# Layer-0 operand splitting extended to every chunk, with the partial-sum rectify moved from ScalarE to GpSimd and the chunk schedule re-spaced

A Trainium2 kernel in raw Bass, reviewed for correctness before it was run.

## The reference

~~~python
import numpy as np
import jax
import jax.numpy as jnp
def _softmax(x, axis=-1):
    return jax.nn.softmax(x, axis=axis)
def _gelu(x):
    return jax.nn.gelu(x, approximate=True)
def _silu(x):
    return jax.nn.silu(x)
def _sigmoid(x):
    return jax.nn.sigmoid(x)
def _layernorm(x, axis=-1, eps=1e-05):
    m = jnp.mean(x, axis=axis, keepdims=True)
    v = jnp.var(x, axis=axis, keepdims=True)
    return (x - m) / jnp.sqrt(v + eps)
def _scatter_add(tgt, idx, src, axis=0):
    return tgt.at[idx].add(src)
def _segment_sum(src, seg, n):
    return jax.ops.segment_sum(src, seg, n)
kernel_name = 'mk_dlrm_tower_d1_rec_r8_890407'
def setup_inputs(seed: int=0):
    np.random.seed(seed)
    _w = jnp.asarray
    def _rec_inputs():
        import jax
        import jax.numpy as jnp
        _tk = jax.random.key(seed)
        dense_ctx = jax.random.normal(jax.random.fold_in(_tk, 190), (512, 16), jnp.float32)
        ids = jnp.stack([jax.random.randint(jax.random.fold_in(_tk, 200 + f), (512,), 0, v, jnp.int32) for f, v in enumerate([1250, 125000, 125000, 125000, 12500, 12500, 1250, 1250, 125000, 12500, 12500, 125000, 12500, 1000, 125000, 1000, 12500, 125000, 1000, 12500, 1000, 1000, 1000, 1000, 1250, 1000, 1250, 1000, 1000, 1000, 1250, 1250])], axis=1)
        tbl_0 = 0.05 * jax.random.normal(jax.random.fold_in(_tk, 500 + 0), (1250, 32), jnp.float32)
        tbl_1 = 0.05 * jax.random.normal(jax.random.fold_in(_tk, 500 + 1), (125000, 32), jnp.float32)
        tbl_2 = 0.05 * jax.random.normal(jax.random.fold_in(_tk, 500 + 2), (125000, 32), jnp.float32)
        tbl_3 = 0.05 * jax.random.normal(jax.random.fold_in(_tk, 500 + 3), (125000, 32), jnp.float32)
        tbl_4 = 0.05 * jax.random.normal(jax.random.fold_in(_tk, 500 + 4), (12500, 32), jnp.float32)
        tbl_5 = 0.05 * jax.random.normal(jax.random.fold_in(_tk, 500 + 5), (12500, 32), jnp.float32)
        tbl_6 = 0.05 * jax.random.normal(jax.random.fold_in(_tk, 500 + 6), (1250, 32), jnp.float32)
        tbl_7 = 0.05 * jax.random.normal(jax.random.fold_in(_tk, 500 + 7), (1250, 32), jnp.float32)
        tbl_8 = 0.05 * jax.random.normal(jax.random.fold_in(_tk, 500 + 8), (125000, 32), jnp.float32)
        tbl_9 = 0.05 * jax.random.normal(jax.random.fold_in(_tk, 500 + 9), (12500, 32), jnp.float32)
        tbl_10 = 0.05 * jax.random.normal(jax.random.fold_in(_tk, 500 + 10), (12500, 32), jnp.float32)
        tbl_11 = 0.05 * jax.random.normal(jax.random.fold_in(_tk, 500 + 11), (125000, 32), jnp.float32)
        tbl_12 = 0.05 * jax.random.normal(jax.random.fold_in(_tk, 500 + 12), (12500, 32), jnp.float32)
        tbl_13 = 0.05 * jax.random.normal(jax.random.fold_in(_tk, 500 + 13), (1000, 32), jnp.float32)
        tbl_14 = 0.05 * jax.random.normal(jax.random.fold_in(_tk, 500 + 14), (125000, 32), jnp.float32)
        tbl_15 = 0.05 * jax.random.normal(jax.random.fold_in(_tk, 500 + 15), (1000, 32), jnp.float32)
        tbl_16 = 0.05 * jax.random.normal(jax.random.fold_in(_tk, 500 + 16), (12500, 32), jnp.float32)
        tbl_17 = 0.05 * jax.random.normal(jax.random.fold_in(_tk, 500 + 17), (125000, 32), jnp.float32)
        tbl_18 = 0.05 * jax.random.normal(jax.random.fold_in(_tk, 500 + 18), (1000, 32), jnp.float32)
        tbl_19 = 0.05 * jax.random.normal(jax.random.fold_in(_tk, 500 + 19), (12500, 32), jnp.float32)
        tbl_20 = 0.05 * jax.random.normal(jax.random.fold_in(_tk, 500 + 20), (1000, 32), jnp.float32)
        tbl_21 = 0.05 * jax.random.normal(jax.random.fold_in(_tk, 500 + 21), (1000, 32), jnp.float32)
        tbl_22 = 0.05 * jax.random.normal(jax.random.fold_in(_tk, 500 + 22), (1000, 32), jnp.float32)
        tbl_23 = 0.05 * jax.random.normal(jax.random.fold_in(_tk, 500 + 23), (1000, 32), jnp.float32)
        tbl_24 = 0.05 * jax.random.normal(jax.random.fold_in(_tk, 500 + 24), (1250, 32), jnp.float32)
        tbl_25 = 0.05 * jax.random.normal(jax.random.fold_in(_tk, 500 + 25), (1000, 32), jnp.float32)
        tbl_26 = 0.05 * jax.random.normal(jax.random.fold_in(_tk, 500 + 26), (1250, 32), jnp.float32)
        tbl_27 = 0.05 * jax.random.normal(jax.random.fold_in(_tk, 500 + 27), (1000, 32), jnp.float32)
        tbl_28 = 0.05 * jax.random.normal(jax.random.fold_in(_tk, 500 + 28), (1000, 32), jnp.float32)
        tbl_29 = 0.05 * jax.random.normal(jax.random.fold_in(_tk, 500 + 29), (1000, 32), jnp.float32)
        tbl_30 = 0.05 * jax.random.normal(jax.random.fold_in(_tk, 500 + 30), (1250, 32), jnp.float32)
        tbl_31 = 0.05 * jax.random.normal(jax.random.fold_in(_tk, 500 + 31), (1250, 32), jnp.float32)
        _rk = jax.random.fold_in(_tk, 7)
        W_top1 = 0.0606339 * jax.random.normal(jax.random.fold_in(_tk, 801), (272, 512), jnp.float32)
        W_top2 = 0.0441942 * jax.random.normal(jax.random.fold_in(_tk, 802), (512, 256), jnp.float32)
        W_top3 = 0.0625 * jax.random.normal(jax.random.fold_in(_tk, 803), (256, 1), jnp.float32)
        b_top1 = jnp.zeros((512,), jnp.float32)
        b_top2 = jnp.zeros((256,), jnp.float32)
        return (dense_ctx, ids, tbl_0, tbl_1, tbl_2, tbl_3, tbl_4, tbl_5, tbl_6, tbl_7, tbl_8, tbl_9, tbl_10, tbl_11, tbl_12, tbl_13, tbl_14, tbl_15, tbl_16, tbl_17, tbl_18, tbl_19, tbl_20, tbl_21, tbl_22, tbl_23, tbl_24, tbl_25, tbl_26, tbl_27, tbl_28, tbl_29, tbl_30, tbl_31, W_top1, b_top1, W_top2, b_top2, W_top3)
    dense_ctx, ids, tbl_0, tbl_1, tbl_2, tbl_3, tbl_4, tbl_5, tbl_6, tbl_7, tbl_8, tbl_9, tbl_10, tbl_11, tbl_12, tbl_13, tbl_14, tbl_15, tbl_16, tbl_17, tbl_18, tbl_19, tbl_20, tbl_21, tbl_22, tbl_23, tbl_24, tbl_25, tbl_26, tbl_27, tbl_28, tbl_29, tbl_30, tbl_31, W_top1, b_top1, W_top2, b_top2, W_top3 = _rec_inputs()
    def _L0_rec_setup():
        import jax, jax.numpy as jnp
        import numpy as np
        B, F, D = (512, 32, 32)
        LAYER_SIZE = [128, 128]
        def _cin_forward(inputs, filters):
            x0 = inputs
            prev = inputs
            outs = []
            for W in filters:
                z = jnp.einsum('bhd,bmd->bhmd', x0, prev)
                b, h, m, d = z.shape
                z = z.reshape(b, h * m, d)
                cur = jnp.einsum('bpd,pn->bnd', z, W[0])
                cur = jax.nn.relu(cur)
                prev = cur
                outs.append(cur)
            result = jnp.concatenate(outs, axis=1)
            return jnp.sum(result, axis=-1)
        key = jax.random.key(seed)
        k1, k2, k3 = jax.random.split(key, 3)
        inputs = jax.random.normal(k1, (B, F, D), dtype=jnp.float32)
        field_nums = [F] + LAYER_SIZE
        filter_0 = jax.random.normal(k2, (1, field_nums[0] * field_nums[0], field_nums[1]), dtype=jnp.float32) * 0.05
        filter_1 = jax.random.normal(k3, (1, field_nums[0] * field_nums[1], field_nums[2]), dtype=jnp.float32) * 0.05
        return {'inputs': inputs, 'filter_0': filter_0, 'filter_1': filter_1}
    _L0_rec_all = _L0_rec_setup()
    _L0_rec_in = {k: v for k, v in _L0_rec_all.items() if k in ('filter_0', 'filter_1')}
    del _L0_rec_all
    return {'dense_ctx': dense_ctx, 'ids': ids, 'tbl_0': tbl_0, 'tbl_1': tbl_1, 'tbl_2': tbl_2, 'tbl_3': tbl_3, 'tbl_4': tbl_4, 'tbl_5': tbl_5, 'tbl_6': tbl_6, 'tbl_7': tbl_7, 'tbl_8': tbl_8, 'tbl_9': tbl_9, 'tbl_10': tbl_10, 'tbl_11': tbl_11, 'tbl_12': tbl_12, 'tbl_13': tbl_13, 'tbl_14': tbl_14, 'tbl_15': tbl_15, 'tbl_16': tbl_16, 'tbl_17': tbl_17, 'tbl_18': tbl_18, 'tbl_19': tbl_19, 'tbl_20': tbl_20, 'tbl_21': tbl_21, 'tbl_22': tbl_22, 'tbl_23': tbl_23, 'tbl_24': tbl_24, 'tbl_25': tbl_25, 'tbl_26': tbl_26, 'tbl_27': tbl_27, 'tbl_28': tbl_28, 'tbl_29': tbl_29, 'tbl_30': tbl_30, 'tbl_31': tbl_31, 'W_top1': W_top1, 'b_top1': b_top1, 'W_top2': W_top2, 'b_top2': b_top2, 'W_top3': W_top3, 'L0_rec_filter_0': _L0_rec_in['filter_0'], 'L0_rec_filter_1': _L0_rec_in['filter_1']}
def reference(dense_ctx, ids, tbl_0, tbl_1, tbl_2, tbl_3, tbl_4, tbl_5, tbl_6, tbl_7, tbl_8, tbl_9, tbl_10, tbl_11, tbl_12, tbl_13, tbl_14, tbl_15, tbl_16, tbl_17, tbl_18, tbl_19, tbl_20, tbl_21, tbl_22, tbl_23, tbl_24, tbl_25, tbl_26, tbl_27, tbl_28, tbl_29, tbl_30, tbl_31, W_top1, b_top1, W_top2, b_top2, W_top3, L0_rec_filter_0, L0_rec_filter_1):
    import jax
    import jax.numpy as jnp
    def _L0_rec_ref(inputs, filter_0, filter_1):
        import jax, jax.numpy as jnp
        import numpy as np
        B, F, D = (512, 32, 32)
        LAYER_SIZE = [128, 128]
        def _cin_forward(inputs, filters):
            x0 = inputs
            prev = inputs
            outs = []
            for W in filters:
                z = jnp.einsum('bhd,bmd->bhmd', x0, prev)
                b, h, m, d = z.shape
                z = z.reshape(b, h * m, d)
                cur = jnp.einsum('bpd,pn->bnd', z, W[0])
                cur = jax.nn.relu(cur)
                prev = cur
                outs.append(cur)
            result = jnp.concatenate(outs, axis=1)
            return jnp.sum(result, axis=-1)
        return _cin_forward(inputs, (filter_0, filter_1))
    e = jnp.stack([tbl_0[ids[:, 0]], tbl_1[ids[:, 1]], tbl_2[ids[:, 2]], tbl_3[ids[:, 3]], tbl_4[ids[:, 4]], tbl_5[ids[:, 5]], tbl_6[ids[:, 6]], tbl_7[ids[:, 7]], tbl_8[ids[:, 8]], tbl_9[ids[:, 9]], tbl_10[ids[:, 10]], tbl_11[ids[:, 11]], tbl_12[ids[:, 12]], tbl_13[ids[:, 13]], tbl_14[ids[:, 14]], tbl_15[ids[:, 15]], tbl_16[ids[:, 16]], tbl_17[ids[:, 17]], tbl_18[ids[:, 18]], tbl_19[ids[:, 19]], tbl_20[ids[:, 20]], tbl_21[ids[:, 21]], tbl_22[ids[:, 22]], tbl_23[ids[:, 23]], tbl_24[ids[:, 24]], tbl_25[ids[:, 25]], tbl_26[ids[:, 26]], tbl_27[ids[:, 27]], tbl_28[ids[:, 28]], tbl_29[ids[:, 29]], tbl_30[ids[:, 30]], tbl_31[ids[:, 31]]], axis=1)
    z = _L0_rec_ref(e, L0_rec_filter_0, L0_rec_filter_1)
    z = z.reshape(z.shape[0], -1)
    h = jnp.concatenate([z, dense_ctx], axis=1)
    h = jnp.maximum(h @ W_top1 + b_top1, 0.0)
    h = jnp.maximum(h @ W_top2 + b_top2, 0.0)
    y = h @ W_top3
    return y
_drawn_inputs = setup_inputs
def setup_inputs(seed=0):
    import zlib
    import numpy as np
    out = dict(_drawn_inputs(seed))
    spreads = {'b_top1': (0.0, 0.432), 'b_top2': (0.0, 0.423)}
    factors = {'tbl_0': 5.844,
     'tbl_1': 6.294,
     'tbl_2': 5.84,
     'tbl_3': 6.175,
     'tbl_4': 5.98,
     'tbl_5': 5.976,
     'tbl_6': 6.192,
     'tbl_7': 6.382,
     'tbl_8': 5.933,
     'tbl_9': 6.174,
     'tbl_10': 5.99,
     'tbl_11': 6.07,
     'tbl_12': 6.333,
     'tbl_13': 6.006,
     'tbl_14': 6.258,
     'tbl_15': 5.945,
     'tbl_16': 5.934,
     'tbl_17': 6.024,
     'tbl_18': 5.974,
     'tbl_19': 5.743,
     'tbl_20': 5.589,
     'tbl_21': 6.279,
     'tbl_22': 6.007,
     'tbl_23': 6.174,
     'tbl_24': 6.567,
     'tbl_25': 6.182,
     'tbl_26': 5.928,
     'tbl_27': 5.877,
     'tbl_28': 6.042,
     'tbl_29': 6.025,
     'tbl_30': 6.646,
     'tbl_31': 5.858,
     'L0_rec_filter_1': 8.0}
    for name, (base, spread) in spreads.items():
        noise = np.random.default_rng([zlib.crc32(name.encode()), seed]).standard_normal(out[name].shape)
        drawn = base * np.exp(spread * noise) if base else spread * noise
        out[name] = jnp.asarray(drawn.astype(out[name].dtype))
    for name, factor in factors.items():
        out[name] = (out[name] * factor).astype(out[name].dtype)
    return out
~~~

## The kernel before

This version passed the check below.

Parts that the change does not touch are left out, as marked.

~~~python
from contextlib import ExitStack
import numpy as np
import concourse.bass as bass
from concourse import mybir
F32 = mybir.dt.float32
F32R = mybir.dt.float32r
I32 = mybir.dt.int32
U32 = mybir.dt.uint32
ALU = mybir.AluOpType
ACT = mybir.ActivationFunctionType
AX = mybir.AxisListType
B, F, D, N, DENSE = 512, 32, 32, 128, 16
TOP1, TOP2 = 512, 256
STACK = 64 + DENSE + 1
TOP_LOADS = 6
P = 128
BT = P // D
GB = 16
DT = P // GB
TILES = B // BT
TG = 4
GROUPS = TILES // TG
COLS = TG * P
KP = 5
SH = P // F
BANK = 512
HB = BANK // N
NK = F // HB
RING = 6
SLOTS = 3
BUFS = 3
LASTK = KP - 1
WHOLE = 1
SPLIT = KP - WHOLE
WARM_UP = 10
FIRST_ROWS = SLOTS * TG
PICKS = {"first": 0, 0: 1, 1: 2, 2: 3, 3: 4, 4: 5}
PICK_ORDER = (4, 0, 1, 2, 3)
W1_LOADS = 4
ACT_BANKS = ((0, 1, 3, 5, 6),) * TG
DVE_BANKS = tuple(tuple(k for k in range(NK) if k not in a) for a in ACT_BANKS)
FOLD = 6
HALVES = 2
def signals(banks, g, u, k):
    if k < 0:
        g, u, k = (g, u - 1, k + NK) if u else (g.plus(-1), TG - 1, k + NK)
    return g.times(sum(map(len, banks)), sum(map(len, banks[:u])) + sum(x <= k for x in banks[u]))
class Group:
    def __init__(self, i, r):
        self.i, self.r = (i if 0 <= r < SLOTS else i + r // SLOTS), r % SLOTS
    def plus(self, n):
        return Group(self.i, self.r + n)
    def times(self, k, add=0):
        return self.i * (SLOTS * k) + (self.r * k + add)
    def uses(self, k):
        return self.i * k + k
def wait(engine, semaphore, value):
    if not isinstance(value, int) or value > 0:
        engine.wait_ge(semaphore, value)
def over_groups(engine, body):
    body(Group(0, 0), 0)
    body(Group(0, 1), 1)
    loops = (GROUPS - 2) // SLOTS - 1
    with engine.Fori(0, loops) as i:
        for r in range(2, 2 + SLOTS):
            body(Group(i, r), None)
    for g in range(2 + SLOTS * loops, GROUPS):
        body(Group(g // SLOTS, g % SLOTS), g)
LAST = Group((GROUPS - 1) // SLOTS, (GROUPS - 1) % SLOTS)
def tower(nc, ids, bounds, copy_of, ones_of_b, picks, table, dense_x, dense_w, w0a, w0b, w1, wt1, wt2, bt2, wt3, y):
    ctx = ExitStack()
    with ctx:
        def sb(name, shape, dt=F32):
            return ctx.enter_context(nc.sbuf_tensor(name, shape, dt))
        def sem(name):
            return ctx.enter_context(nc.semaphore(name))
        et = nc.dram_tensor("et_scratch", [2 * F, B * D], F32, kind="Internal").ap()
        ids_sb = sb("ids_sb", [P, TILES], I32)
        idf = sb("idf", [P, TILES])
        neg = sb("neg", [P, TILES])
        bounds_sb = sb("bounds_sb", [P, 3])
        rows = sb("rows", [P, TILES + TG], U32)
        rows_now = sb("rows_now", [P, SLOTS, TG], U32)
        gat = sb("gat", [P, SLOTS, TG * D])
        es = sb("es", [P, SLOTS, TG, F])
        first = sb("first", [P, COLS])
        second = sb("second", [P, KP, COLS])
        z = sb("z", [P, KP, COLS])
        z_hi = sb("z_hi", [P, KP, COLS], F32R)
        z_lo = sb("z_lo", [P, KP, COLS], F32R)
        copy_sb = sb("copy_sb", [P, 2])
        picks_sb = sb("picks_sb", [P, BT, 2, P + P // 2])
        c_both = sb("c_both", [P, SLOTS, 2 * COLS], F32R)
        w0_sum = sb("w0_sum", [P, KP, N])
        w0_hi = sb("w0_hi", [P, KP, N], F32R)
# ... lines 96 to 98 left out
        prod = sb("prod", [P, BUFS, F // 2, N, 2])
        csum = sb("csum", [P, SLOTS, N, TG])
        c1_parts = sb("c1_parts", [P, N, TG])
        c1 = sb("c1", [P, SLOTS, N])
        ones_b = sb("ones_b", [P, GB])
        h0 = sb("h0", [P, B])
# ... lines 105 to 128 left out
        ps_y = ctx.enter_context(nc.psum_tensor("ps_y", [P, RING, BANK], F32))
        ps_c = ctx.enter_context(nc.psum_tensor("ps_c", [P, COLS], F32))
        ps_h1 = ctx.enter_context(nc.psum_tensor("ps_h1", [P, B], F32))
# ... lines 132 to 148 left out
        sp_passed = sem("sp_passed")
        gathered = [sem(f"gathered{s}") for s in range(SLOTS)]
        et_written = sem("et_written")
        pairs_in = [sem(f"pairs_in{k}") for k in range(KP)]
# ... lines 153 to 165 left out
        folded = sem("folded")
        reduced = sem("reduced")
        parts_rectified = sem("parts_rectified")
        c1_ready = sem("c1_ready")
        h1_done = sem("h1_done")
        end_rectified = sem("end_rectified")
# ... lines 172 to 186 left out
        def before(g, u, n=1):
            return (g, u - n) if u >= n else (g.plus(-1), u + TG - n)
        def bank_of(g, u, k):
            return (NK * (TG * g.r + u) + k) % RING
# ... lines 191 to 194 left out
        def _(sp):
# ... lines 196 to 213 left out
            def pairs(g, following=False):
# ... lines 215 to 217 left out
                if following:
                    stage(g.plus(1))
                for copy in range(2):
                    here = et[copy * F:(copy + 1) * F, bass.ds(cols, COLS)].rearrange("f (b c) -> b f c", b=BT)
                    sp.dma_start(here, gat[:, g.r, :]).then_inc(et_written, 16)
                sp.wait_ge(et_written, g.times(32))
                sp.sem_inc(sp_passed, 1)
                wait(sp, z_ready, g.times(KP))
                sp.sem_inc(sp_passed, 1)
                row = B * D
                lead = et[0:1, bass.ds(cols, COLS)]
                def shifted(rows_on, step):
                    return bass.AP(tensor=lead.tensor, offset=lead.offset + rows_on * row,
                                   ap=[[row, F], [step, SH], [1, COLS]])
                sp.dma_start(first[:, :], shifted(0, 0)).then_inc(pairs_in[0], 16)
                for k in range(KP):
                    sp.dma_start(second[:, k, :], shifted(SH * k, row if k < LASTK else 0)).then_inc(pairs_in[k], 16)
            for g in range(1, SLOTS):
                pairs(Group(0, g))
            sp.wait_ge(rows_step, 10)
            sp.wait_ge(rows_past, 1)
            stage(Group(0, SLOTS))
            sp.dma_start(wt1_sb[:, :, :], wt1[0:2 * P, :].rearrange("(k p) n -> p k n", p=P)).then_inc(top_in, 16)
            sp.dma_start(dense_w_sb[:, :], dense_w).then_inc(top_in, 16)
            sp.dma_start(wt2_sb[:, :, :], wt2.rearrange("(k p) n -> p k n", p=P)).then_inc(top_in, 16)
            sp.dma_start(wt3_sb[:, :], wt3).then_inc(top_in, 16)
            sp.dma_start(bt2_sb[:, :], bt2).then_inc(top_in, 16)
            sp.dma_start(dense_x_sb[:, :], dense_x).then_inc(top_in, 16)
            def body(g, number):
                if number is None or number + SLOTS < GROUPS:
                    pairs(g.plus(SLOTS), number is None or number + SLOTS + 1 < GROUPS)
            over_groups(sp, body)
            sp.wait_ge(act_top, 3)
            sp.dma_start(y, y_sb[:, :]).then_inc(y_out, 16)
            sp.wait_ge(y_out, 16)
        @block.gpsimd
        def _(pool):
            def gather(g, tiles):
                if 0 in tiles:
                    pool.wait_ge(es_ready, g.times(1, 1 - SLOTS))
                    wait(pool, et_written, g.times(32, -32 * SLOTS))
                    pool.wait_ge(rows_staged, g.times(16, 16 * (1 - SLOTS)))
                    pool.sem_inc(pool_passed, 1)
                for u in tiles:
                    pool.indirect_dma_start(
                        out=gat[:, g.r, u * D:(u + 1) * D], out_offset=None, in_=table,
                        in_offset=bass.IndirectOffsetOnAxis(ap=rows_now[:, g.r, u:u + 1], axis=0),
                    ).then_inc(gathered[g.r], 16)
            def split_z(g, k):
                pool.wait_ge(z_hi_ready, g.times(SPLIT, k + 1 - WHOLE))
                wait(pool, l0_done, g.times(1))
                nc.gpsimd.tensor_tensor(z_lo[:, k, :], z[:, k, :], z_hi[:, k, :].bitcast(F32),
                                        ALU.subtract).then_inc(z_lo_ready, 1)
            def multiply(g, k):
                pool.wait_ge(pairs_in[k], g.times(32 if k == 0 else 16))
                if k < WHOLE:
                    wait(pool, l0_done, g.times(1))
                else:
                    wait(pool, z_lo_ready, g.times(SPLIT, k + 1 - KP))
                nc.gpsimd.tensor_tensor(z[:, k, :], first[:, :], second[:, k, :], ALU.mult).then_inc(z_ready, 1)
            def fold(g, u):
                last_bank = 2 * FOLD // HB - 1
                pool.wait_ge(act_scaled, signals(ACT_BANKS, g, u, last_bank))
                pool.wait_ge(dve_scaled, signals(DVE_BANKS, g, u, last_bank))
                buf = buffer_of(g, u)
                low, high = prod[:, buf, 0:FOLD // 2, :, :], prod[:, buf, FOLD // 2:FOLD, :, :]
                nc.gpsimd.tensor_tensor(high, high, low, ALU.add).then_inc(folded, 1)
            nc.gpsimd.memset(picks_sb[:, :, :, :], 0.0).then_inc(picks_zeroed, 1)
            pool.wait_ge(rows_step, 5)
            for n in range(FIRST_ROWS):
                pool.indirect_dma_start(
                    out=gat[:, n // TG, n % TG * D:(n % TG + 1) * D], out_offset=None, in_=table,
                    in_offset=bass.IndirectOffsetOnAxis(ap=rows[:, n:n + 1], axis=0),
                ).then_inc(gathered[n // TG], 16)
            Z_AT_FIRST = {0: ((1, 0), (1, 1), (1, 2)), 1: ((1, 3), (1, 4)), 3: ((2, 0),)}
            Z_LO_AT_FIRST = {1: (1,), 2: (2, 3, 4)}
            Z_AT = {0: ((1, 1), (1, 2), (1, 3)), 1: ((1, 4),), 3: ((2, 0),)}
            Z_LO_AT = {1: (1, 2), 2: (3, 4)}
            def body(g, number):
                more = number is None or number + 1 < GROUPS
                for u in range(TG):
                    products = (Z_AT_FIRST if number == 0 else Z_AT).get(u, ())
                    splits = (Z_LO_AT_FIRST if number == 0 else Z_LO_AT).get(u, ()) if more else ()
                    for n in range(max(len(products), len(splits))):
                        if n < len(products) and (number is None or number + products[n][0] < GROUPS):
                            multiply(g.plus(products[n][0]), products[n][1])
                        if n < len(splits):
                            split_z(g.plus(1), splits[n])
                    if u >= 2 and (number is None or number + SLOTS < GROUPS):
                        gather(g.plus(SLOTS), ((0,), (1, 2, 3))[u - 2])
                    fold(g, u)
                    if number == GROUPS - 1 and u < 3:
                        low, whole, high, rounded = remainders[u]
                        pool.wait_ge(top_hi_ready, rounded)
                        nc.gpsimd.tensor_tensor(low, whole, high.bitcast(F32), ALU.subtract).then_inc(top_lo_ready, 1)
            remainders = ((wt1_lo[:, :, :], wt1_sb[:, :, :], wt1_hi[:, :, :], 1), (wt2_lo, wt2_sb[:, :, :], wt2_hi, 4),
                          (h0_lo[:, :], h0[:, :], h0_hi[:, :], 5))
            over_groups(pool, body)
            pool.wait_ge(h1_ready, 1)
            pool.wait_ge(h1_hi_ready, 1)
            nc.gpsimd.tensor_tensor(h1_lo[:, early], h1[:, early], h1_hi[:, early].bitcast(F32),
                                    ALU.subtract).then_inc(h1_lo_ready, 1)
        @block.scalar
        def _(act):
            def split_z(g, k):
                act.wait_ge(z_ready, g.times(KP, k + 1))
                wait(act, l0_done, g.times(1))
                nc.scalar.activation(z_hi[:, k, :], z[:, k, :], ACT.Copy,
                                     scale=copy_sb[:, 0:1] if k == LASTK else 1.0).then_inc(z_hi_ready, 1)
            def rectify_first(tiles, hi_ready):
                act.wait_ge(l0_done, 1)
                cols = slice(tiles.start * P, tiles.stop * P)
                nc.scalar.activation(c_hi[:, 0, cols], ps_c[:, cols], ACT.Relu).then_inc(hi_ready, 1)
            def rectify_hi(g):
                act.wait_ge(l0_done, g.times(1, 1))
                if not isinstance(g.i, int) or g.i > 0:
                    act.wait_ge(h0_done, g.times(1, 1 - SLOTS))
                nc.scalar.activation(c_hi[:, g.r, :], ps_c[:, :], ACT.Relu).then_inc(c_hi_ready, 1)
            def rectify_parts(g):
                act.wait_ge(reduced, g.times(TG * HALVES, TG * HALVES))
                wait(act, c1_ready, g.times(1))
                nc.scalar.activation(c1_parts[:, :, :], csum[:, g.r, :, :], ACT.Relu).then_inc(parts_rectified, 1)
            def round_top(out, whole):
                nc.scalar.activation(out, whole, ACT.Copy).then_inc(top_hi_ready, 1)
            def rectify_end(u):
                act.wait_ge(reduced, LAST.times(TG * HALVES, (u + 1) * HALVES))
                nc.scalar.activation(c1_end[:, u, :], csum[:, LAST.r, :, u], ACT.Relu).then_inc(end_rectified, 1)
            def scale(g, u, k):
                if k == ACT_BANKS[u][0]:
                    if u == 0:
                        act.wait_ge(es_ready, g.times(1, 1))
                    wait(act, reduced, g.times(TG * HALVES, (u + 1 - BUFS) * HALVES))
                act.wait_ge(y_ready, g.times(TG * NK, u * NK + k + 1))
                for j in range(HB):
                    h = HB * k + j
                    last = nc.scalar.activation(prod[:, buffer_of(g, u), h // 2, :, h % 2],
                                                ps_y[:, bank_of(g, u, k), j * N:(j + 1) * N], ACT.Copy,
                                                scale=es[:, g.r, u, h:h + 1])
                last.then_inc(act_scaled, 1)
            def round_w1(banks):
                for k in banks:
                    act.wait_ge(w1_in[k * W1_LOADS // NK], 16)
                    nc.scalar.activation(w1_hi[:, k * HB:(k + 1) * HB, :], w1_raw[:, k * HB:(k + 1) * HB, :],
                                         ACT.Copy).then_inc(w1_hi_ready, 1)
            round_w1((0, 1))
            act.wait_ge(picked, 1)
            nc.scalar.activation(first[:, :], ps_y[:, PICKS["first"], :], ACT.Copy).then_inc(first_copied, 1)
            act.wait_ge(w0_in, 48)
            act.wait_ge(z_ready, 1)
            nc.scalar.activation(z_hi[:, LASTK, :], z[:, LASTK, :], ACT.Copy, scale=copy_sb[:, 0:1]).then_inc(z_hi_ready, SPLIT)
            round_w1((2, 3, 4, 5))
            rectify_first(slice(0, 1), first_c_hi)
            rectify_first(slice(1, TG), c_hi_ready)
            round_w1((6, 7))
            def body(g, number):
                more = number is None or number + 1 < GROUPS
                for u in range(TG):
                    for k in range(NK):
                        if number == 0 and (u, k) == (2, 0):
                            act.wait_ge(w1_lo_ready, NK)
                        if k in ACT_BANKS[u]:
                            scale(g, u, k)
                        for (n, chunk), at in (Z_HI_AT_FIRST if number == 0 else Z_HI_AT).items():
                            if at == (u, k) and (number is None or number + n < GROUPS):
                                split_z(g.plus(n), chunk)
                        if (u, k) == (1, 6) and number != 0:
                            rectify_parts(g.plus(-1))
                        if number == GROUPS - 1 and (u, k) == (0, 4):
                            act.wait_ge(top_in, TOP_LOADS * 16)
                            act.wait_ge(l0_done, GROUPS)
                            round_top(wt1_hi[:, :, :], wt1_sb[:, :, :])
                        if number == GROUPS - 1 and (u, k) == (0, 7):
                            round_top(dense_x_r[:, :], dense_x_sb[:, :])
                        if number == GROUPS - 1 and (u, k) == (1, 2):
                            round_top(dense_w_r[:, :], dense_w_sb[:, :])
                        if number == GROUPS - 1 and (u, k) == (1, 4):
                            round_top(wt2_hi, wt2_sb[:, :, :])
                        if number == GROUPS - 1 and (u, k) == (2, 1):
                            act.wait_ge(h0_done, GROUPS)
                            round_top(h0_hi[:, :], h0[:, :])
                        if number == GROUPS - 1 and (u, k) in ((2, 7), (3, 5)):
                            rectify_end(u - 2)
                        if more and (u, k) == (3, 1):
                            rectify_hi(g.plus(1))
            Z_HI_AT_FIRST = {(1, 1): (0, 5), (1, 2): (0, 7), (1, 3): (1, 1), (1, 4): (1, 5)}
            Z_HI_AT = {(1, 1): (0, 3), (1, 2): (0, 5), (1, 3): (1, 0), (1, 4): (1, 5)}
            over_groups(act, body)
            act.wait_ge(h1_done, GROUPS - 1)
            nc.scalar.activation(h1_hi[:, early], ps_h1[:, early], ACT.Copy).then_inc(h1_hi_ready, 1)
            nc.scalar.activation(h1[:, early], ps_h1[:, early], ACT.Copy).then_inc(h1_ready, 1)
            rectify_end(2)
            rectify_end(3)
            act.wait_ge(h1_done, GROUPS)
            nc.scalar.activation(h1_hi[:, late], ps_h1[:, late], ACT.Copy).then_inc(h1_hi_ready, 1)
            for j in range(TOP1 // P):
                act.wait_ge(mm_top, j + 1)
                nc.scalar.activation(a1_hi[:, j, :], ps_a1[j], ACT.Relu).then_inc(a1_hi_ready, 1)
            for j in range(TOP2 // P):
                act.wait_ge(mm_top, 5 + j)
                nc.scalar.activation(a2[:, j, :], ps_a2[j], ACT.Relu, bias=bt2_sb[:, j:j + 1]).then_inc(act_top, 1)
            act.wait_ge(mm_top, 7)
            nc.scalar.activation(y_sb[:, :], ps_out[0:1, :], ACT.Copy).then_inc(act_top, 1)
        @block.vector
        def _(dve):
            nc.vector.memset(rows[:, TILES:TILES + TG], 0).then_inc(rows_past, 1)
            dve.wait_ge(ids_in, 32)
            for part, at in ((slice(0, FIRST_ROWS), 0), (slice(FIRST_ROWS, TILES), 5)):
                nc.vector.tensor_copy(idf[:, part], ids_sb[:, part]).then_inc(rows_step, 1)
                dve.wait_ge(rows_step, at + 1)
                nc.vector.tensor_scalar(neg[:, part], idf[:, part], 0.0, bounds_sb[:, 1:2], ALU.is_lt,
                                        ALU.mult).then_inc(rows_step, 1)
                dve.wait_ge(rows_step, at + 2)
                nc.vector.tensor_tensor(idf[:, part], idf[:, part], neg[:, part], ALU.add).then_inc(rows_step, 1)
                dve.wait_ge(rows_step, at + 3)
                nc.vector.tensor_scalar(neg[:, part], idf[:, part], 0.0, bounds_sb[:, 0:1], ALU.max,
                                        ALU.min).then_inc(rows_step, 1)
                dve.wait_ge(rows_step, at + 4)
                nc.vector.tensor_scalar(rows[:, part], neg[:, part], bounds_sb[:, 2:3], None, ALU.add).then_inc(rows_step, 1)
            dve.wait_ge(w0_in, 48)
            nc.vector.tensor_tensor(w0_sum[:, :, :], w0a_sb, w0b_sb, ALU.add).then_inc(w0_step, 1)
            dve.wait_ge(w0_step, 1)
            nc.vector.tensor_copy(w0_hi[:, :, :], w0_sum[:, :, :]).then_inc(w0_step, 1)
            dve.wait_ge(w0_step, 2)
            nc.vector.tensor_tensor(w0_lo[:, 0:LASTK, :], w0_sum[:, 0:LASTK, :], w0_hi[:, 0:LASTK, :].bitcast(F32),
                                    ALU.subtract).then_inc(w_ready, 1)
            nc.vector.scalar_tensor_tensor(out=w0_lo[:, LASTK, :], in0=w0_hi[:, LASTK, :].bitcast(F32), scalar=copy_sb[:, 1:2],
                                           in1=w0_sum[:, LASTK, :], op0=ALU.mult, op1=ALU.add).then_inc(w_ready, 1)
            def turn(g):
                dve.wait_ge(gathered[g.r], g.uses(16 * TG))
                nc.vector.transpose(es[:, g.r, :, :], gat[:, g.r, :].rearrange("p (u o d) -> p o u d", u=TG, d=DT)).then_inc(es_ready, 1)
            def multiply_picked(k, place):
                dve.wait_ge(picked, place)
                nc.vector.tensor_tensor(z[:, k, :], first[:, :], ps_y[:, PICKS[k], :], ALU.mult).then_inc(z_ready, 1)
            def rest_first(tiles, lo_ready):
                dve.wait_ge(first_c_hi, 1)
                dve.wait_ge(c_hi_ready, 1)
                cols = slice(tiles.start * P, tiles.stop * P)
                nc.vector.scalar_tensor_tensor(out=c_lo[:, 0, cols], in0=ps_c[:, cols], scalar=0.0,
                                               in1=c_hi[:, 0, cols].bitcast(F32),
                                               op0=ALU.max, op1=ALU.subtract).then_inc(lo_ready, 1)
            def rest_c(g):
                dve.wait_ge(c_hi_ready, g.times(1, 1))
                nc.vector.scalar_tensor_tensor(out=c_lo[:, g.r, :], in0=ps_c[:, :], scalar=0.0, in1=c_hi[:, g.r, :].bitcast(F32),
                                               op0=ALU.max, op1=ALU.subtract).then_inc(c_lo_ready, 1)
            def sum_h0(g):
                dve.wait_ge(c_lo_ready, g.times(1, 1))
# ... lines 464 to 467 left out
            def scale(g, u, k):
                if k == DVE_BANKS[u][0]:
                    if u == 0:
                        dve.wait_ge(es_ready, g.times(1, 1))
                    wait(dve, reduced, g.times(TG * HALVES, (u + 1 - BUFS) * HALVES))
                dve.wait_ge(y_ready, g.times(TG * NK, u * NK + k + 1))
                fields = slice(HB * k, HB * (k + 1))
# ... lines 475 to 480 left out
            def reduce(g, u, half):
                if half == 0:
                    dve.wait_ge(folded, g.times(TG, u + 1))
                    dve.wait_ge(act_scaled, signals(ACT_BANKS, g, u, NK - 1))
                    dve.wait_ge(dve_scaled, signals(DVE_BANKS, g, u, NK - 1))
                maps = slice(half * N // HALVES, (half + 1) * N // HALVES)
                nc.vector.tensor_reduce(csum[:, g.r, maps, u], prod[:, buffer_of(g, u), FOLD // 2:F // 2, maps, :].rearrange("p a n t -> p n a t"),
                                        AX.XY, ALU.add).then_inc(reduced, 1)
            def add_parts(g):
                dve.wait_ge(parts_rectified, g.times(1, 1))
                nc.vector.tensor_reduce(c1[:, g.r, :], c1_parts[:, :, :], AX.X, ALU.add).then_inc(c1_ready, 1)
            def rest_w1(k):
                dve.wait_ge(w1_hi_ready, k + 1)
# ... lines 494 to 515 left out
            def body(g, number):
                more = number is None or number + 1 < GROUPS
                for u in range(TG):
                    for k in range(NK):
# ... lines 520 to 530 left out
                        if (u, k) == (2, 4) and number != 0:
                            add_parts(g.plus(-1))
                        if k == 6 and closing:
                            reduce(g, 2, 1)
# ... lines 535 to 544 left out
                        if more and (u, k) == (2, 3):
                            turn(g.plus(1))
                        if more and (u, k) == (3, 3):
                            rest_c(g.plus(1))
            over_groups(dve, body)
            for half in range(HALVES):
                reduce(LAST, TG - 1, half)
            dve.wait_ge(h1_hi_ready, 2)
            nc.vector.tensor_tensor(h1_lo[:, late], ps_h1[:, late], h1_hi[:, late].bitcast(F32),
                                    ALU.subtract).then_inc(last_h1_lo, 1)
            for j in range(TOP1 // P):
                dve.wait_ge(a1_hi_ready, j + 1)
                nc.vector.scalar_tensor_tensor(out=a1_lo[:, j, :], in0=ps_a1[j], scalar=0.0, in1=a1_hi[:, j, :].bitcast(F32),
                                               op0=ALU.max, op1=ALU.subtract).then_inc(a1_lo_ready, 1)
        @block.tensor
        def _(pe):
            def layer0(g, k, number=None):
                if k == 0:
                    wait(pe, c_lo_ready, g.times(1))
                if k < WHOLE or (number == 0 and k < LASTK):
                    if number == 0:
                        pe.wait_ge(z_ready, PICK_ORDER.index(k) + 1)
                    else:
                        pe.wait_ge(z_ready, g.times(KP, k + 1))
                    nc.tensor.matmul(ps_c[:, :], w0_sum[:, k, :], z[:, k, :].rearrange("p (b o d) -> p o b d", b=GB, d=DT),
                                     start=(k == 0), stop=False)
                    return
                pe.wait_ge(z_lo_ready, g.times(SPLIT, k + 1 - WHOLE))
                high, low = (x[:, k, :].rearrange("p (b o d) -> p o b d", b=GB, d=DT) for x in (z_hi, z_lo))
                if k == LASTK:
                    nc.tensor.matmul(ps_c[:, :], w0_lo[:, k, :], low, start=False, stop=True).then_inc(l0_done, 1)
                    return
                nc.tensor.matmul(ps_c[:, :], w0_hi[:, k, :], high, start=(k == 0), stop=False)
                nc.tensor.matmul(ps_c[:, :], w0_lo[:, k, :], high, start=False, stop=False)
                nc.tensor.matmul(ps_c[:, :], w0_hi[:, k, :], low, start=False, stop=False)
            def layer1(g, u, k, number, parts=("hi", "lo")):
                if number is None or number > 0 or NK * u + k >= RING:
                    wait(pe, act_scaled, signals(ACT_BANKS, g, u, k - RING))
                    wait(pe, dve_scaled, signals(DVE_BANKS, g, u, k - RING))
                if number == 0 and u == 0:
                    pe.wait_ge(w1_lo_ready, k + 1)
                out = ps_y[:, bank_of(g, u, k), :]
                hi, lo = (x[:, g.r, u * P:(u + 1) * P] for x in (c_hi, c_lo))
                w_hi, w_lo = (x[:, k * HB:(k + 1) * HB, :].rearrange("p h n -> p (h n)") for x in (w1_hi, w1_lo))
                if "hi" in parts:
                    nc.tensor.matmul(out, hi, w_hi, start=True, stop=False)
                    nc.tensor.matmul(out, hi, w_lo, start=False, stop=False)
                if "lo" not in parts:
                    return
                if number == 0 and u == 0 and k == 0:
                    pe.wait_ge(first_c_lo, 1)
                elif k == 0 and u == (1 if number == 0 else 0):
                    pe.wait_ge(c_lo_ready, g.times(1, 1))
                nc.tensor.matmul(out, lo, w_hi, start=False, stop=True).then_inc(y_ready, 1)
            def sum_h1(g):
                pe.wait_ge(c1_ready, g.times(1, 1))
                nc.tensor.matmul(ps_h1[:, bass.ds(g.times(GB), GB)], c1[:, g.r, :], ones_b[:, :],
                                 start=True, stop=True).then_inc(h1_done, 1)
            pe.wait_ge(ones_in, 16)
            pe.wait_ge(w_ready, 2)
            for n in range(WARM_UP):
                nc.tensor.matmul(ps_y[:, 0, :], w0_hi[:, 0, :], w0_hi[:, 0:BANK // N, :].rearrange("p k n -> p (k n)"),
                                 start=True, stop=True)
            pe.wait_ge(picks_in, 16 * BT)
            pe.wait_ge(gathered[0], 16 * TG)
            for load in ("first",) + PICK_ORDER:
                table_of, shift = {"first": (1, 0), LASTK: (1, P // 2)}.get(load) or (0, 16 * load)
                for q in range(BT):
                    last = nc.tensor.matmul(ps_y[:, PICKS[load], q * P:(q + 1) * P], picks_sb[:, q, table_of, shift:shift + P],
                                            gat[:, 0, :], start=True, stop=True)
                last.then_inc(picked, 1)
            for k in range(KP):
                layer0(Group(0, 0), k, 0)
            Z_USED_AT_FIRST = ((1, 1), (1, 6), (2, 2), (2, 5), (2, 7))
            Z_USED_AT = ((0, 6), (1, 6), (2, 1), (2, 4), (2, 6))
            def body(g, number):
                more = number is None or number + 1 < GROUPS
                z_used_at = Z_USED_AT_FIRST if number == 0 else Z_USED_AT
                for u in range(TG):
                    if number == 0 and u == 0:
                        pe.wait_ge(first_c_hi, 1)
                    elif u == (1 if number == 0 else 0):
                        pe.wait_ge(c_hi_ready, g.times(1, 1))
                    for k in range(NK):
                        if number == 0 and u == 0 and k < 2:
                            layer1(g, u, k, number, ("hi",))
                            if k == 1:
                                layer1(g, u, 0, number, ("lo",))
                                layer1(g, u, 1, number, ("lo",))
                        else:
                            layer1(g, u, k, number)
                        if more and (u, k) in z_used_at:
                            layer0(g.plus(1), z_used_at.index((u, k)))
                        if (u, k) == (3, 3) and number != 0:
                            sum_h1(g.plus(-1))
                        if number == GROUPS - 1 and (u, k) == (3, 5):
                            pe.wait_ge(c_lo_ready, GROUPS)
                            pe.wait_ge(top_lo_ready, 3)
                            pe.wait_ge(stacked_rest, 2)
                            top_start(0)
            def top_start(j):
                cols = slice(j * P, (j + 1) * P)
                nc.tensor.matmul(ps_a1[j], dense_w_r[:, cols], dense_x_r[:, :], start=True, stop=False)
                nc.tensor.matmul(ps_a1[j], wt1_hi[:, 0, cols], h0_hi[:, :], start=False, stop=False)
                nc.tensor.matmul(ps_a1[j], wt1_lo[:, 0, cols], h0_hi[:, :], start=False, stop=False)
                nc.tensor.matmul(ps_a1[j], wt1_hi[:, 0, cols], h0_lo[:, :], start=False, stop=False)
            def add_h1(j, columns, weights, values, stop):
                return nc.tensor.matmul(ps_a1[j][:, columns], weights[:, 1, j * P:(j + 1) * P], values[:, columns],
                                        start=False, stop=stop)
            def sum_end(u):
                pe.wait_ge(end_rectified, u + 1)
                return nc.tensor.matmul(ps_h1[:, late], c1_end[:, u, :], ones_b[:, :], start=(u == 0), stop=(u == TG - 1))
            over_groups(pe, body)
            for j in range(1, TOP1 // P):
                pe.wait_ge(act_scaled, signals(ACT_BANKS, LAST, TG - 1, NK - RING + j - 1))
                pe.wait_ge(dve_scaled, signals(DVE_BANKS, LAST, TG - 1, NK - RING + j - 1))
                top_start(j)
            pe.wait_ge(h1_hi_ready, 1)
            for j in range(TOP1 // P):
                add_h1(j, early, wt1_hi, h1_hi, False)
                add_h1(j, early, wt1_lo, h1_hi, False)
            pe.wait_ge(h1_lo_ready, 1)
            for j in range(TOP1 // P):
                add_h1(j, early, wt1_hi, h1_lo, False)
            sum_end(0)
            sum_end(1)
            sum_end(2)
            sum_end(3).then_inc(h1_done, 1)
            pe.wait_ge(h1_hi_ready, 2)
            for j in range(TOP1 // P):
                add_h1(j, late, wt1_hi, h1_hi, False)
                add_h1(j, late, wt1_lo, h1_hi, False)
            pe.wait_ge(last_h1_lo, 1)
            for j in range(TOP1 // P):
# ... lines 679 to 735 left out
def kernel(**inputs):
# ... lines 737 to 744 left out
    arrays = {
        "ids": np.ascontiguousarray(x["ids"].reshape(GROUPS, BT, TG, F).transpose(1, 3, 0, 2).reshape(P, TILES)),
        "bounds": np.tile(np.stack([counts - 1, counts, bases], 1).astype(np.float32), (BT, 1)),
        "copy_of": np.tile(np.array([[0, 0], [1, 0], [0, -1], [0, 0]], np.float32), (F, 1)),
# ... lines 749 to 751 left out
        "dense_x": stacked(x["dense_ctx"].T, np.ones((1, B), np.float32)),
        "dense_w": stacked(x["W_top1"][2 * P:], x["b_top1"][None, :]),
        "w0a": w0[rows_a],
        "w0b": w0[rows_b],
# ... lines 756 to 762 left out
    args = [nc.dram_tensor(n, a.shape, mybir.dt.from_np(a.dtype), kind="ExternalInput").ap() for n, a in arrays.items()]
    y = nc.dram_tensor("y", (1, B), F32, kind="ExternalOutput").ap()
# ... lines 765 to 768 left out
~~~

## The change

The change sets WHOLE to 0, so every layer-0 chunk of z after the first group is split into high and low float32r parts, and chunk 0 is now multiplied in three fast matmuls instead of one full float32 matmul. To pay for the extra split on ScalarE, `rectify_parts` moves to GpSimd as a `tensor_scalar` max with 0. The tables that place products, splits, roundings and layer-0 matmuls within a group are re-spaced so that the next group's first two chunks are prepared a group ahead. The four gathers are rebalanced to two and two.

~~~diff
--- before.py
+++ after.py
@@ -29,9 +29,9 @@
 RING = 6
 SLOTS = 3
 BUFS = 3
 LASTK = KP - 1
-WHOLE = 1
+WHOLE = 0
 SPLIT = KP - WHOLE
 WARM_UP = 10
 FIRST_ROWS = SLOTS * TG
 PICKS = {"first": 0, 0: 1, 1: 2, 2: 3, 3: 4, 4: 5}
@@ -274,8 +274,12 @@
                     wait(pool, l0_done, g.times(1))
                 else:
                     wait(pool, z_lo_ready, g.times(SPLIT, k + 1 - KP))
                 nc.gpsimd.tensor_tensor(z[:, k, :], first[:, :], second[:, k, :], ALU.mult).then_inc(z_ready, 1)
+            def rectify_parts(g):
+                pool.wait_ge(reduced, g.times(TG * HALVES, TG * HALVES))
+                wait(pool, c1_ready, g.times(1))
+                nc.gpsimd.tensor_scalar(c1_parts[:, :, :], csum[:, g.r, :, :], 0.0, None, ALU.max).then_inc(parts_rectified, 1)
             def fold(g, u):
                 last_bank = 2 * FOLD // HB - 1
                 pool.wait_ge(act_scaled, signals(ACT_BANKS, g, u, last_bank))
                 pool.wait_ge(dve_scaled, signals(DVE_BANKS, g, u, last_bank))
@@ -288,12 +292,12 @@
                 pool.indirect_dma_start(
                     out=gat[:, n // TG, n % TG * D:(n % TG + 1) * D], out_offset=None, in_=table,
                     in_offset=bass.IndirectOffsetOnAxis(ap=rows[:, n:n + 1], axis=0),
                 ).then_inc(gathered[n // TG], 16)
-            Z_AT_FIRST = {0: ((1, 0), (1, 1), (1, 2)), 1: ((1, 3), (1, 4)), 3: ((2, 0),)}
-            Z_LO_AT_FIRST = {1: (1,), 2: (2, 3, 4)}
-            Z_AT = {0: ((1, 1), (1, 2), (1, 3)), 1: ((1, 4),), 3: ((2, 0),)}
-            Z_LO_AT = {1: (1, 2), 2: (3, 4)}
+            Z_AT_FIRST = {0: ((1, 0), (1, 1), (1, 2)), 1: ((1, 3), (1, 4)), 3: ((2, 0), (2, 1))}
+            Z_LO_AT_FIRST = {1: (0, 1), 2: (2, 3, 4)}
+            Z_AT = {0: ((1, 2), (1, 3)), 1: ((1, 4),), 3: ((2, 0), (2, 1))}
+            Z_LO_AT = {0: (0, 1), 1: (2, 3), 2: (4,)}
             def body(g, number):
                 more = number is None or number + 1 < GROUPS
                 for u in range(TG):
                     products = (Z_AT_FIRST if number == 0 else Z_AT).get(u, ())
@@ -303,10 +307,12 @@
                             multiply(g.plus(products[n][0]), products[n][1])
                         if n < len(splits):
                             split_z(g.plus(1), splits[n])
                     if u >= 2 and (number is None or number + SLOTS < GROUPS):
-                        gather(g.plus(SLOTS), ((0,), (1, 2, 3))[u - 2])
+                        gather(g.plus(SLOTS), ((0, 1), (2, 3))[u - 2])
                     fold(g, u)
+                    if u == 1 and number != 0:
+                        rectify_parts(g.plus(-1))
                     if number == GROUPS - 1 and u < 3:
                         low, whole, high, rounded = remainders[u]
                         pool.wait_ge(top_hi_ready, rounded)
                         nc.gpsimd.tensor_tensor(low, whole, high.bitcast(F32), ALU.subtract).then_inc(top_lo_ready, 1)
@@ -332,12 +338,8 @@
                 act.wait_ge(l0_done, g.times(1, 1))
                 if not isinstance(g.i, int) or g.i > 0:
                     act.wait_ge(h0_done, g.times(1, 1 - SLOTS))
                 nc.scalar.activation(c_hi[:, g.r, :], ps_c[:, :], ACT.Relu).then_inc(c_hi_ready, 1)
-            def rectify_parts(g):
-                act.wait_ge(reduced, g.times(TG * HALVES, TG * HALVES))
-                wait(act, c1_ready, g.times(1))
-                nc.scalar.activation(c1_parts[:, :, :], csum[:, g.r, :, :], ACT.Relu).then_inc(parts_rectified, 1)
             def round_top(out, whole):
                 nc.scalar.activation(out, whole, ACT.Copy).then_inc(top_hi_ready, 1)
             def rectify_end(u):
                 act.wait_ge(reduced, LAST.times(TG * HALVES, (u + 1) * HALVES))
@@ -379,10 +381,8 @@
                             scale(g, u, k)
                         for (n, chunk), at in (Z_HI_AT_FIRST if number == 0 else Z_HI_AT).items():
                             if at == (u, k) and (number is None or number + n < GROUPS):
                                 split_z(g.plus(n), chunk)
-                        if (u, k) == (1, 6) and number != 0:
-                            rectify_parts(g.plus(-1))
                         if number == GROUPS - 1 and (u, k) == (0, 4):
                             act.wait_ge(top_in, TOP_LOADS * 16)
                             act.wait_ge(l0_done, GROUPS)
                             round_top(wt1_hi[:, :, :], wt1_sb[:, :, :])
@@ -398,10 +398,10 @@
                         if number == GROUPS - 1 and (u, k) in ((2, 7), (3, 5)):
                             rectify_end(u - 2)
                         if more and (u, k) == (3, 1):
                             rectify_hi(g.plus(1))
-            Z_HI_AT_FIRST = {(1, 1): (0, 5), (1, 2): (0, 7), (1, 3): (1, 1), (1, 4): (1, 5)}
-            Z_HI_AT = {(1, 1): (0, 3), (1, 2): (0, 5), (1, 3): (1, 0), (1, 4): (1, 5)}
+            Z_HI_AT_FIRST = {(1, 0): (0, 3), (1, 1): (0, 5), (1, 2): (0, 7), (1, 3): (1, 1), (1, 4): (1, 5), (2, 0): (3, 4), (2, 1): (3, 7)}
+            Z_HI_AT = {(2, 0): (3, 4), (2, 1): (3, 7), (1, 2): (0, 2), (1, 3): (0, 5), (1, 4): (1, 5)}
             over_groups(act, body)
             act.wait_ge(h1_done, GROUPS - 1)
             nc.scalar.activation(h1_hi[:, early], ps_h1[:, early], ACT.Copy).then_inc(h1_hi_ready, 1)
             nc.scalar.activation(h1[:, early], ps_h1[:, early], ACT.Copy).then_inc(h1_ready, 1)
@@ -614,10 +614,10 @@
                                             gat[:, 0, :], start=True, stop=True)
                 last.then_inc(picked, 1)
             for k in range(KP):
                 layer0(Group(0, 0), k, 0)
-            Z_USED_AT_FIRST = ((1, 1), (1, 6), (2, 2), (2, 5), (2, 7))
-            Z_USED_AT = ((0, 6), (1, 6), (2, 1), (2, 4), (2, 6))
+            Z_USED_AT_FIRST = ((1, 3), (1, 6), (2, 2), (2, 5), (2, 7))
+            Z_USED_AT = ((1, 1), (1, 4), (2, 1), (2, 4), (2, 6))
             def body(g, number):
                 more = number is None or number + 1 < GROUPS
                 z_used_at = Z_USED_AT_FIRST if number == 0 else Z_USED_AT
                 for u in range(TG):
~~~

## The check

The check is the build for the chip, then a run in the instruction-level simulator with its race detector on. The run must end, and the outputs must be finite and agree with the reference within bounds. The ways it can end:

A. it passes
B. a data race: two accesses to the same memory (SBUF, PSUM or DRAM) that nothing orders, a PSUM bank conflict among them
C. a semaphore race: a wait that different increments can meet, or an increment or clear that is not ordered with a wait and can change what the wait sees
D. deadlock or hang: instructions wait on each other for ever, whether the build finds the cycle, the simulator stops, or the run times out
E. NaN or inf turns up in an output or on the way
F. wrong values: finite, but they differ from the reference by more than the check allows
G. a read of memory that was never written or still holds another tile's data, or an access out of bounds
H. the build refuses the kernel: no space, an operand or instruction that the hardware rules do not allow, or a check of the builder such as low-precision accumulation
I. the chip stops the program with an error

## The review, before the run

**z across the group 0 to group 1 boundary (least trusted).** Group 0 does not follow the split path. In `layer0`, `k < WHOLE or (number == 0 and k < LASTK)` still makes TensorE read `z[:, k, :]` directly for k = 0..3. Those four matmuls carry no increment. Only the k = 4 matmul increments `l0_done`.

The next writer of `z[:, 0, :]` is GpSimd's `multiply(Group(0,1), 0)`, its first instruction after the initial gathers. With WHOLE = 1 it took the branch `wait(pool, l0_done, g.times(1))`, meaning `l0_done` >= 1. That ordered it after all of group 0's layer-0 reads, and program order covered chunks 1..3 too.

With WHOLE = 0 that branch is dead. The call now waits for two things:
- `z_lo_ready` >= 5 + (0 + 1 - 5) = 1. Group 0's increment comes from splitting its last chunk. That split cannot depend on the layer-0 reads of chunks 0..3, because none of them signals. TensorE's k = 4 matmul itself waits for `z_lo_ready` >= 5.
- `pairs_in[0]` >= 32. The shown SP path waits for `et_written` and `z_ready` >= 5. That proves VectorE finished writing z, which is what allows TensorE's k = 3 read to begin. It does not show that the reads ended. Following `z_ready` back through `picked` reaches only the pick matmuls, which precede layer 0 on TensorE.

No visible chain therefore runs from `layer0(0, 0)` reading `z[:, 0, :]` to the GpSimd write. Chunks 1 and 2, also multiplied at u = 0, are equally open. Chunk 3 comes at u = 1 after `fold(0, 0)`, whose waits on scaled banks imply `y_ready`. TensorE raises that after layer 0, so chunk 3 is covered.

The `l0_done` wait in GpSimd's `split_z(1, 0)` comes only at u = 1, too late for chunks 0..2. In time, the DMA of `first` and `second` probably lets the matmuls finish first, so values would likely be right. A detector that goes by ordering should still report it.

**z for later groups.** Safe. From group 1 on only ScalarE and GpSimd read z. `split_z` on GpSimd waits for `z_hi_ready`, and `multiply(g, k)` waits for `z_lo_ready` >= 5(g-1)+k+1, so both readers are covered.

**z_hi and z_lo reuse.** Safe. Both `split_z` functions wait for `l0_done` >= g before overwriting TensorE's previous operands.

**Counts.** z_hi order is 0..4 then (2,0), (2,1) in the first body, then 2, 3, 4, 0, 1. Products and splits also stay in ascending order per group. Group 0 raises `z_hi_ready` by SPLIT = 5. The matching `z_lo_ready` increment is not shown and is assumed to use SPLIT too.

**Deadlock.**
- First body: TensorE at (1,3) needs `z_lo_ready` 6, which GpSimd gives at u = 1 before `fold(0, 1)`. (2,2) needs 8, given at u = 2.
- Steady state: (1,1) and (1,4) use splits from u = 0, (2,1) and (2,4) from u = 1, and (2,6) from u = 2.
- ScalarE at (3,4) needs `multiply(g+2, 0)`, the first GpSimd work of u = 3, and `l0_done` from (2,6).
- No cycle found.

**rectify_parts on GpSimd.** It waits for `reduced` >= 8g+8, and `c1_ready` protects `c1_parts`. VectorE's `add_parts` at (2,4) waits for `parts_rectified`. There are 31 calls for groups 0..30, and the last group uses `rectify_end`. Both operands are in SBUF, so the rule in the Trainium skill's PSUM page that GpSimd cannot touch PSUM is respected.

**Gathers.** Two and two still make four per group. The slot waits stay on the call containing tile 0, which comes first.

**Tail.** With GROUPS = 32, the guards `number + n < GROUPS` agree between ScalarE and GpSimd at groups 29, 30 and 31.

**Numerics and reads.** `w0_hi[:, 0]`, `w0_lo[:, 0]`, `z_hi` and `z_lo` all have chunk 0 and are written. `start=(k == 0)` is present in the split branch. Three float32r products already served chunks 1..3.

Chances: A 10%, B 79%, C 4%, D 3%, E 0.5%, F 1%, G 0.5%, H 1.5%, I 0.5%.

Forecast: B.

## The result

The version failed with a data race.

~~~text
RaceCondition: Single-core race (core 0)
WRITE(z) without proper synchronization with prior op READ(z) which is PE instruction #35, but this WRITE is only synchronized with PE instructions through #34.
Prior Instruction I-2965 :  PE Matmult wait:S[z_ready]>=2 out=[dt.float32@ps_c_set:[[512, 128], [1, 512]]] in=[dt.float32@z_set:[[2560, 128], [8, 4], [32, 16], [1, 8]], dt.float32@w0_sum_set:[[640, 128], [1, 128]]] start_tensor_calc=True stop_tensor_calc=False tile_size=(128, 128) tile_position=(0, 0) 
Current Instruction I-352 :  PL TensorTensor wait:S[z_lo_ready]>=1 out=[dt.float32@z_set:[[2560, 128], [1, 512]]] in=[dt.float32@first_set:[[512, 128], [1, 512]], dt.float32@second_set:[[2560, 128], [1, 512]]] op=AluOpType.mult  update:S[z_ready]++1
~~~

## The repair

A later version passed the same check. Against the failing version:

~~~diff
--- before.py
+++ after.py
@@ -264,26 +264,27 @@
                         in_offset=bass.IndirectOffsetOnAxis(ap=rows_now[:, g.r, u:u + 1], axis=0),
                     ).then_inc(gathered[g.r], 16)
             def split_z(g, k):
                 pool.wait_ge(z_hi_ready, g.times(SPLIT, k + 1 - WHOLE))
                 wait(pool, l0_done, g.times(1))
                 nc.gpsimd.tensor_tensor(z_lo[:, k, :], z[:, k, :], z_hi[:, k, :].bitcast(F32),
                                         ALU.subtract).then_inc(z_lo_ready, 1)
             def multiply(g, k):
                 pool.wait_ge(pairs_in[k], g.times(32 if k == 0 else 16))
-                if k < WHOLE:
+                if k < WHOLE or (isinstance(g.i, int) and g.times(1) == 1):
                     wait(pool, l0_done, g.times(1))
                 else:
                     wait(pool, z_lo_ready, g.times(SPLIT, k + 1 - KP))
                 nc.gpsimd.tensor_tensor(z[:, k, :], first[:, :], second[:, k, :], ALU.mult).then_inc(z_ready, 1)
             def rectify_parts(g):
                 pool.wait_ge(reduced, g.times(TG * HALVES, TG * HALVES))
                 wait(pool, c1_ready, g.times(1))
+                pool.sem_inc(pool_passed, 1)
                 nc.gpsimd.tensor_scalar(c1_parts[:, :, :], csum[:, g.r, :, :], 0.0, None, ALU.max).then_inc(parts_rectified, 1)
             def fold(g, u):
                 last_bank = 2 * FOLD // HB - 1
                 pool.wait_ge(act_scaled, signals(ACT_BANKS, g, u, last_bank))
                 pool.wait_ge(dve_scaled, signals(DVE_BANKS, g, u, last_bank))
                 buf = buffer_of(g, u)
                 low, high = prod[:, buf, 0:FOLD // 2, :, :], prod[:, buf, FOLD // 2:FOLD, :, :]
                 nc.gpsimd.tensor_tensor(high, high, low, ALU.add).then_inc(folded, 1)
             nc.gpsimd.memset(picks_sb[:, :, :, :], 0.0).then_inc(picks_zeroed, 1)
~~~

## Which parts matter

Each of these was run through the same check:

- only the part of the repair at lines 273 to 273 (from `if k < WHOLE:`) of the failing version: passed the check
- only the part of the repair at lines 281 to 281 (from `nc.gpsimd.tensor_scalar(c1_parts[:, :, :], csum[:, g.r, :, :], 0.0, No`) of the failing version: failed with a data race, as before

## Why

**The fault.** Setting `WHOLE = 0` empties the branch `if k < WHOLE:` in GpSimd's `multiply`. That branch held the wait `wait(pool, l0_done, g.times(1))`, which came before the first overwrite of `z` for each later group. Group 0 still needs this wait, because `layer0` sends it down the direct path through a separate condition: `if k < WHOLE or (number == 0 and k < LASTK)`. TensorE therefore still reads `z[:, 0..3, :]` itself for group 0, with four matmuls that raise no semaphore. Only the `k == LASTK` matmul raises `l0_done`.

**The two instructions in the message.** The READ waits for `z_ready` >= 2 and takes `w0_sum`. In `PICK_ORDER` = (4, 0, 1, 2, 3) chunk 0 has index 1, and 1 + 1 = 2, so the READ is `layer0(Group(0, 0), 0, 0)`. The WRITE is `multiply(Group(0, 1), 0)`. Its wait is now `g.times(SPLIT, k + 1 - KP)` = 5 + 1 - 5 = 1, the printed `S[z_lo_ready]>=1`.

**Why "only synchronized through #34".** TensorE issues `WARM_UP` = 10 matmuls and then 6 pick loads of `BT` = 4, which makes 34. If each matmul call counts as one instruction, #34 is the last pick and #35 is the first layer-0 matmul. Followed through the printed lines, the write's waits lead back to the picks (the values of `place` are in lines left out):
- `multiply` waits for `pairs_in[0]` >= 32.
- SP issues those loads after `wait(sp, z_ready, g.times(KP))`, which is 5.
- VectorE raises `z_ready` in `multiply_picked`, after `dve.wait_ge(picked, place)`.
- `picked` is raised by the pick matmuls.

The other wait cannot reach further. The `k == LASTK` matmul itself waits for `z_lo_ready` >= 5, so group 0's five counts exist before `l0_done` does, and none of them can report that chunks 0..3 have been read.

In the version before, chunk 0 waited for `l0_done` >= 1. GpSimd's program order carried that wait to the chunks after it. The places of (1,0), (1,1) and (1,2) in `Z_AT_FIRST` did not change.

**The repair.** The condition becomes `k < WHOLE or (isinstance(g.i, int) and g.times(1) == 1)`. For `Group(0, 1)`, `times(1)` is 1, so all products of group 1 wait for `l0_done` >= 1. This is a cure and does not merely silence the check. The increment sits on the last of group 0's layer-0 matmuls, and the Trainium skill's TensorE page states that matmuls complete in program order. The count also follows `z_lo_ready` >= 5, so the replaced wait is not lost. From group 1 on, layer 0 on TensorE reads `z_hi` and `z_lo` and not `z`, so the `z_lo_ready` wait covers the readers of `z` that the later groups' products overwrite.

This line alone passed. The added `pool.sem_inc(pool_passed, 1)` alone failed with a data race, as before, so it plays no part in this failure. The move of `rectify_parts`, the gather split and the new schedule tables all remain in the passing version, so they are not the cause.

**Not settled.** The checker named only chunk 0. By the same reading chunks 1 and 2 were open too, while chunk 3 was ordered through `fold(0, 0)`. Neither was run separately. Whether the values would have come out wrong was not run. The printed lines do not show who waits on `pool_passed` or what its extra increment is for.

## On a chip

It could do harm: the Trainium skill's architecture overview says engines run in parallel and are ordered only by semaphores, so GpSimd could overwrite `z` while TensorE still reads it and spoil group 0's `ps_c`. The write also waits for DMAs issued after `z_ready` reaches 5, so the reads may usually finish first. No chip run is shown.

## The review in hindsight

The review was right in letter and cause, and it named both instructions of the message. The deciding step was to set the two branches on `WHOLE` side by side: `layer0` keeps group 0 on the direct path through `number == 0 and k < LASTK`, while for `multiply` it found "With WHOLE = 0 that branch is dead." It then computed the replacement wait as `z_lo_ready` >= 1, the value the tool printed. It followed `z_ready` back through `picked` and stopped at "the pick matmuls, which precede layer 0 on TensorE", which fits the boundary the tool reports between #34 and #35.

It also did not count `z_lo_ready` as cover, because none of the four reads signals and the matmul that raises `l0_done` itself waits for it. Its remark that values would "likely be right" is an expectation about timing that no run tested. The steps it closed elsewhere agree with the run of the one-line repair, which passed with the rest of the change in place.

## What to carry to other kernels

When a constant selects between two paths, list every use of it and check that the producer and the consumer still choose the same path for the first trip, which often has its own extra condition. A wait inside a branch that becomes empty may also have guarded a reader that did not move to the new path. For a buffer that is written again, find, for each engine that reads it, the semaphore raised when its last read completes, and follow the writer's waits back to it. A count that can be complete before that read has ended proves nothing about the read.
